# Edge-token vision tower with masked attention and soft mixture of experts

A Trainium2 kernel in raw Bass, and a series of changes to it. Each change is traced through the code, then its result is given.

The kernel takes 16 images of 256 by 256 in four groups of four; a device loop runs the first three groups and the last is written out again. Five engine streams are ordered only by explicit semaphores: the sync engine moves images, half-expert weights and results, and Pool splits each weight tile into a rounded part and a remainder in a ring of four slots. The tensor engine builds each split product from three matmuls in eight PSUM banks, the scalar engine does copies, exponentials and Gelu, and the vector engine forms remainders, maxima and sums. There are eight experts with J = 8 hidden tiles each, and weights are loaded half an expert at a time. Pool gives several semaphores a starting count, for example RING on `tile_free` and one on `eo_summed`, and the waits on them are raised to match.

## The inputs

The reference program's inputs, by name, type and shape:

~~~text
x: float32 [16, 3, 256, 256]
cls_tok: float32 [1, 1, 256]
L0_tok_scharr: float32 [2, 1, 3, 3]
L0_attn_WQ: float32 [256, 256]
L0_attn_WK: float32 [256, 256]
L0_attn_WV: float32 [256, 256]
L0_ffn_norm_gamma: float32 [256]
L0_ffn_slot_norm_gamma: float32 [256]
L0_ffn_slot_embeds: float32 [8, 128, 256]
L0_ffn_w1: float32 [8, 256, 1024]
L0_ffn_b1: float32 [8, 1024]
L0_ffn_w2: float32 [8, 1024, 256]
L0_ffn_b2: float32 [8, 256]
~~~

## The kernel

This version passes the check below. Parts that the changes do not touch are left out, as marked.

~~~python
import concourse.bass as bass
from concourse import mybir
from contextlib import ExitStack
def vit_tower(
    nc: bass.Bass,
    x: bass.AP,
    cls_tok: bass.AP,
    scharr: bass.AP,
    wq: bass.AP,
    wk: bass.AP,
    wv: bass.AP,
    norm_gamma: bass.AP,
    slot_norm_gamma: bass.AP,
    slot_embeds: bass.AP,
    w1: bass.AP,
    b1: bass.AP,
    w2: bass.AP,
    b2: bass.AP,
    out: bass.AP,
):
    f32 = mybir.dt.float32
    f32r = mybir.dt.float32r
    ALU = mybir.AluOpType
    ACT = mybir.ActivationFunctionType
    AX = mybir.AxisListType
    P = 128
    B = x.shape[0]
    CH = x.shape[1]
    D = x.shape[3]
    R = x.shape[2] // P
    C = D // P
    NQ = R * P
    NT = NQ + 2
    E, DH = b1.shape
    M = slot_embeds.shape[0] * slot_embeds.shape[1]
    G = 4
    NG = B // G
    J = DH // P
    W = G * P
    RING = 4
    GRAY_W = (0.2989, 0.587, 0.114)
    EPS = 1e-5
    SCALE = float(D) ** -0.5
    RMS = float(D) ** 0.5
    BIG = 1e30
    XW = D + 2
    ctx = ExitStack()
    with ctx:
        def sem(name):
            return ctx.enter_context(nc.semaphore(name))
        def keep(name, shape, dt=f32):
            return ctx.enter_context(nc.sbuf_tensor(name, shape, dt))
# ... lines 53 to 115 left out
        def phase(*specs):
            with ExitStack() as s:
                return [s.enter_context(nc.sbuf_tensor(n, sh, dt)) for n, sh, dt in specs]
# ... lines 119 to 151 left out
        ps = ctx.enter_context(nc.psum_tensor("ps", [P, 8 * 512], f32))
        def bank(k, n=1):
            return ps[:, 512 * k:512 * (k + n)]
        passed = sem("passed")
        const_loaded = sem("const_loaded")
        pool_setup = sem("pool_setup")
        masks_ready = sem("masks_ready")
# ... lines 159 to 202 left out
        cneg_ready = sem("cneg_ready")
        cexp_ready = sem("cexp_ready")
        lT_ready = sem("lT_ready")
        tneg_ready = sem("tneg_ready")
# ... lines 207 to 212 left out
        d3_copied = sem("d3_copied")
        slots_ready = sem("slots_ready")
        slots_rounded = sem("slots_rounded")
        slots_split = sem("slots_split")
        w_loaded = sem("w_loaded")
        b2_loaded = sem("b2_loaded")
        w_link = sem("w_link")
        w_split = sem("w_split")
        tile_free = sem("tile_free")
        hbank_free = sem("hbank_free")
        hidden_ready = sem("hidden_ready")
        hT_rounded = sem("hT_rounded")
        hT_split = sem("hT_split")
        eo_summed = sem("eo_summed")
        eo_rounded = sem("eo_rounded")
        eo_split = sem("eo_split")
        crinv_ready = sem("crinv_ready")
        cT_ready = sem("cT_ready")
        cT_rounded = sem("cT_rounded")
        cT_split = sem("cT_split")
        outT_ready = sem("outT_ready")
        outT_copied = sem("outT_copied")
        fin_ready = sem("fin_ready")
        fin_done = sem("fin_done")
        out_stored = sem("out_stored")
        fcls_ready = sem("fcls_ready")
        fcls_done = sem("fcls_done")
        cls_stored = sem("cls_stored")
        block = ctx.enter_context(nc.Block())
        def apart(eng):
            eng.sem_inc(passed, 1)
        def over_groups(eng, body):
            with eng.Fori(0, NG - 1) as g:
                body(g, False)
            body(NG - 1, True)
        @block.sync
        def _(sp):
            rows = lambda a: a.rearrange("(c p) n -> p c n", p=P)
            sp.dma_start(xrow[:, :, :], x[0].rearrange("c (p r) w -> p c (r w)", p=P)).then_inc(x_loaded, 16)
            sp.dma_start(taps[:, :], scharr.rearrange("k a y x -> a (k y x)").to_broadcast([P, 18]))\
              .then_inc(const_loaded, 16)
            sp.dma_start(clsrow[:, :], cls_tok[0].to_broadcast([P, D])).then_inc(const_loaded, 16)
            sp.dma_start(wq_n[:, :, :], rows(wq)).then_inc(const_loaded, 16)
            sp.dma_start(wk_n[:, :, :], rows(wk)).then_inc(const_loaded, 16)
            sp.dma_start(wv_n[:, :, :], rows(wv)).then_inc(const_loaded, 16)
            sp.dma_start(sn_n[:, :, :], slot_embeds.rearrange("e s d -> s e d")).then_inc(const_loaded, 16)
            sp.dma_start(b1_n[:, :], b1.rearrange("e (j p) -> (e j) p", p=P)).then_inc(const_loaded, 16)
            with nc.allow_non_contiguous_dma(reason="two columns of 128 scales"):
                sp.dma_start(gam[:, :], norm_gamma.rearrange("(c p) -> p c", p=P)).then_inc(const_loaded, 16)
                sp.dma_start(sgam[:, :], slot_norm_gamma.rearrange("(c p) -> p c", p=P))\
                  .then_inc(const_loaded, 16)
            def load_image(i):
                sp.wait_ge(gray_done, i)
                sp.dma_start(xrow[:, :, :], x[i].rearrange("c (p r) w -> p c (r w)", p=P))\
                  .then_inc(x_loaded, 16)
            def load_halo(i):
                sp.wait_ge(gray_done, i + 1)
                sp.dma_start(gray[1:113, 0, 1:D + 1], gray[0:112, R, 1:D + 1]).then_inc(halo_loaded, 16)
                sp.dma_start(gray[113:P, 0, 1:D + 1], gray[112:P - 1, R, 1:D + 1]).then_inc(halo_loaded, 16)
                sp.dma_start(gray[0:112, R + 1, 1:D + 1], gray[1:113, 1, 1:D + 1]).then_inc(halo_loaded, 16)
                sp.dma_start(gray[112:P - 1, R + 1, 1:D + 1], gray[113:P, 1, 1:D + 1])\
                  .then_inc(halo_loaded, 16)
            def load_half(g, e, half):
                q = (g * E + e) * 2 + half
                sp.wait_ge(w_split, q * J + 1)
                sp.dma_start(w1_in[:, :, :], w1[e].rearrange("(c p) h -> p c h", p=P)
                             [:, :, half * DH // 2:(half + 1) * DH // 2]).then_inc(w_loaded, 16)
                sp.dma_start(w2_in[:, :, :], w2[e].rearrange("(j p) d -> p j d", p=P)
                             [:, half * J // 2:(half + 1) * J // 2, :]).then_inc(w_loaded, 16)
            def load_b2(g, e):
                sp.wait_ge(eo_summed, g * E + e + 1)
                sp.dma_start(b2_b[:, :], b2[e].rearrange("(a d) -> a d", a=1).to_broadcast([P, D]))\
                  .then_inc(b2_loaded, 16)
            load_halo(0)
            for i in range(1, G):
                load_image(i)
                load_halo(i)
            def group(g, last):
                if last:
                    with sp.Fori(0, E) as e:
                        load_half(g, e, 0)
                        load_half(g, e, 1)
                        load_b2(g, e)
                else:
                    with sp.Fori(0, E // 2) as pair:
                        i = g * G + G + pair
                        load_half(g, pair * 2, 0)
                        load_image_next(g, pair, i)
                        load_half(g, pair * 2, 1)
                        load_b2(g, pair * 2)
                        load_halo(i)
                        load_half(g, pair * 2 + 1, 0)
                        load_half(g, pair * 2 + 1, 1)
                        load_b2(g, pair * 2 + 1)
                for b in range(G):
                    sp.wait_ge(fin_done, g * G + b + 1)
                    sp.dma_start(out[g * G + b, 1:1 + NQ, :].rearrange("(p r) d -> p r d", r=R),
                                 hres[:, b, :, :]).then_inc(out_stored, 16)
                sp.wait_ge(fcls_done, g + 1)
                apart(sp)
                sp.dma_start(out[bass.ds(g * G, G), 0, :], fcls[:, :]).then_inc(cls_stored, 16)
            def load_image_next(g, pair, i):
                sp.wait_ge(slots_split, (g + 1) * G * C)
                load_image(i)
            over_groups(sp, group)
            sp.wait_ge(out_stored, 16 * B + 1)
            sp.wait_ge(cls_stored, 16 * NG + 1)
        @block.gpsimd
        def _(pool):
            pool.sem_inc(tile_free, RING)
            pool.sem_inc(hbank_free, RING)
            pool.sem_inc(hT_split, 2)
            for s in (w_split, eo_summed, out_stored, cls_stored):
                pool.sem_inc(s, 1)
            nc.gpsimd.memset(ident[:, :], 0.0).then_inc(pool_setup, 1)
            nc.gpsimd.memset(upper[:, :, :], 0.0).then_inc(pool_setup, 1)
            pool.wait_ge(pool_setup, 2)
            nc.gpsimd.affine_select(out=ident[:, :], in_=ident[:, :], compare_op=ALU.not_equal, fill=1.0,
                                    base=0, pattern=[[-1, P]], channel_multiplier=1).then_inc(masks_ready, 1)
            for r in range(R):
                v = upper[:, r, 0:NQ].rearrange("p (a b) -> p a b", a=R)
                nc.gpsimd.affine_select(out=v, in_=v, compare_op=ALU.is_ge, fill=1.0, base=r,
                                        pattern=[[-1, R], [-R, P]], channel_multiplier=R)\
                  .then_inc(masks_ready, 1)
                nc.gpsimd.memset(upper[:, r, NT - 1:NT], 1.0).then_inc(masks_ready, 1)
            def split_tile(g, e, j):
                t = (g * E + e) * J + j
                q = (g * E + e) * 2 + j // (J // 2)
                k, jj = j % RING, j % (J // 2)
                if jj == 0:
                    pool.wait_ge(w_loaded, 32 * q + 32)
                pool.wait_ge(tile_free, t + 1)
                apart(pool)
                w1v = w1_in[:, :, jj * P:(jj + 1) * P]
                nc.gpsimd.tensor_copy(w1_hi[:, k, :, :], w1v).then_inc(w_link, 1)
                nc.gpsimd.tensor_copy(w2_hi[:, k, :], w2_in[:, jj, :]).then_inc(w_link, 1)
                pool.wait_ge(w_link, 2 * t + 2)
                nc.gpsimd.tensor_tensor(w1_lo[:, k, :, :], w1v, w1_hi[:, k, :, :].bitcast(f32), ALU.subtract)\
                  .then_inc(w_split, 1)
                nc.gpsimd.tensor_tensor(w2_lo[:, k, :], w2_in[:, jj, :], w2_hi[:, k, :].bitcast(f32),
                                        ALU.subtract).then_inc(w_split, 1)
            def group(g, last):
                pool.wait_ge(slots_split, (g + 1) * G * C)
                apart(pool)
                with pool.Fori(0, E) as e:
                    for j in range(J):
                        split_tile(g, e, j)
            over_groups(pool, group)
        @block.tensor
        def _(pe):
            def mm3(o, w_hi, w_lo, x_hi, x_lo, first, last, shared=False):
                nc.tensor.matmul(o, w_lo, x_hi, start=first, stop=False, skip_group_check=shared)
                nc.tensor.matmul(o, w_hi, x_lo, start=False, stop=False, skip_group_check=shared)
                return nc.tensor.matmul(o, w_hi, x_hi, start=False, stop=last, skip_group_check=shared)
            def transpose(o, i):
                return nc.tensor.transpose(o, i, ident[0:i.shape[0], 0:i.shape[0]])
            pe.wait_ge(const_loaded, 16 * 9)
            pe.wait_ge(masks_ready, 1)
            for ec in range(C):
# ... lines 372 to 424 left out
            def attn_xT(g, b):
                n = g * G + b
                pe.wait_ge(xhat_ready, n + 1)
                if b >= 2:
                    pe.wait_ge(xT_split, n - 1)
                for r in range(R):
                    for c in range(C):
                        m = transpose(bank(b % 2)[:, c * NQ + r * P:c * NQ + (r + 1) * P],
                                      xhat[:, b % 2, r, c * P:(c + 1) * P])
                m.then_inc(xT_ready, 1)
# ... lines 435 to 478 left out
            def disp_yT(g, b):
                n = g * G + b
                pe.wait_ge(y_ready, n + 1)
                if b >= 1:
                    pe.wait_ge(lsb_ready, n * R)
                for r in range(R):
                    for c in range(C):
                        m = transpose(bank(3)[:, c * NQ + r * P:c * NQ + (r + 1) * P],
                                      y[:, b % 2, r, c * P:(c + 1) * P])
                m.then_inc(yT_ready, 1)
# ... lines 489 to 507 left out
                                      lsb[:, r, e * P:(e + 1) * P])
                m.then_inc(lT_ready, 1)
            def disp_slots(g, b):
                n, k = g * G + b, b % 2
                pe.wait_ge(dT_scaled, n + 1)
                if b < G - 1:
                    pe.wait_ge(lsb_ready, n * R + 2 * R)
                for r in range(R):
                    for e in range(E):
                        m = transpose(bank(2 * r + e // 4)[:, e % 4 * P:(e % 4 + 1) * P],
                                      dT[:, e, r * P:(r + 1) * P])
                    m.then_inc(d_ready, 1)
                for e in range(E):
                    m = transpose(bank(4 + e // 4)[0:3, e % 4 * P:(e % 4 + 1) * P], dc3[:, e, :])
                m.then_inc(d3_ready, 1)
                pe.wait_ge(d_split, n * R + R)
                pe.wait_ge(y_split, n + 1)
                pe.wait_ge(d3_copied, n + 1)
                for c in (1, 0):
                    for half in range(2):
                        h = slice(half * 512, (half + 1) * 512)
                        for r in range(R):
                            mm3(bank(4 + 2 * c + half), y_hi[:, k, r, c * P:(c + 1) * P],
                                y_lo[:, k, r, c * P:(c + 1) * P], d_hi[:, r, h], d_lo[:, r, h], r == 0, False)
                        m = nc.tensor.matmul(bank(4 + 2 * c + half), ycls3[:, c * P:(c + 1) * P], d3[:, h],
                                             start=False, stop=True)
                    m.then_inc(slots_ready, 1)
            def hidden(g, e, j):
                t = (g * E + e) * J + j
                k = j % RING
                pe.wait_ge(w_split, 2 * t + 3)
                pe.wait_ge(hbank_free, t + 1)
                for c in range(C):
                    m = mm3(bank(k), w1_hi[:, k, c, :], w1_lo[:, k, c, :],
                            slot_hi[:, e, c * W:(c + 1) * W], slot_lo[:, e, c * W:(c + 1) * W],
                            c == 0, c == C - 1)
                m.then_inc(hidden_ready, 1)
            def expert_out(g, e, j):
                t = (g * E + e) * J + j
                k = j % RING
                pe.wait_ge(hT_split, t + 3)
                if j == 0:
                    pe.wait_ge(eo_summed, g * E + e + 1)
                for b in range(G):
                    o = bank(4 + b // 2)[:, b % 2 * D:(b % 2 + 1) * D]
                    m = mm3(o, hT_hi[:, k, b * P:(b + 1) * P], hT_lo[:, k, b * P:(b + 1) * P],
                            w2_hi[:, k, :], w2_lo[:, k, :], j == 0 and b % 2 == 0, j == J - 1, shared=True)
                m.then_inc(tile_free, 1)
            def comb_cT(g, b):
                n = g * G + b
                if b >= 1:
                    pe.wait_ge(cT_split, n * E // 2)
                for e in range(E):
                    for r in range(R):
                        m = transpose(bank(e // 2)[:, e % 2 * NQ + r * P:e % 2 * NQ + (r + 1) * P],
                                      cexp[:, b, r, e * P:(e + 1) * P])
                    if e % 2:
                        m.then_inc(cT_ready, 1)
            def comb_out(g, b):
                n = g * G + b
                if b == 0:
                    pe.wait_ge(crinv_ready, g + 1)
                    pe.wait_ge(eo_split, (g + 1) * E)
                pe.wait_ge(cT_split, (n + 1) * E // 2)
                if b >= 1:
                    pe.wait_ge(outT_copied, n * C)
                for c in range(C):
                    for e in range(E):
                        o = b * D + c * P
                        m = mm3(bank(4 + c)[:, 0:NT], slot_hi[:, e, o:o + P], slot_lo[:, e, o:o + P],
                                cT_hi[:, b % 2, e, :], cT_lo[:, b % 2, e, :], e == 0, e == E - 1)
                    m.then_inc(outT_ready, 1)
            def comb_fin(g, b):
                n = g * G + b
                pe.wait_ge(outT_copied, n * C + C)
                if b >= 1:
                    pe.wait_ge(fin_done, n)
                for r in range(R):
                    for c in range(C):
                        m = transpose(bank(6)[:, r * D + c * P:r * D + (c + 1) * P],
                                      oT[:, b % 2, c, r * P:(r + 1) * P])
                m.then_inc(fin_ready, 1)
# ... lines 590 to 637 left out
        def _(act):
            copy = lambda o, i, **k: nc.scalar.activation(o, i, ACT.Copy, **k)
            act.wait_ge(const_loaded, 16 * 9)
            for e in range(E):
                nc.scalar.activation(junk[:, 0:D], sn_n[:, e, :], ACT.Square, accum_out=ssq[:, e:e + 1])\
                  .then_inc(square_link, 1)
                act.wait_ge(square_link, e + 1)
            act.sem_inc(act_setup, 1)
            nc.scalar.activation(snorm[:, :], ssq[:, :], ACT.Sqrt).then_inc(act_setup, 1)
            act.wait_ge(halo_zero, 2)
# ... lines 648 to 673 left out
            def gray_start(i):
                act.wait_ge(x_loaded, 16 * i + 16)
                act.wait_ge(edge_done, i)
                copy(acc0[:, :, :], xrow[:, 0, :].rearrange("p (r w) -> p r w", r=R), scale=GRAY_W[0])\
                    .then_inc(gray_first, 1)
            for i in range(G):
                gray_start(i)
            def attn_front(g, b):
                n, k = g * G + b, b % 2
                act.wait_ge(xT_ready, n + 1)
                if b >= 2:
                    act.wait_ge(scores_ready, n - 1)
                copy(xT_hi[:, k, :, 0:NQ], bank(k).rearrange("p (c n) -> p c n", c=C)).then_inc(xT_rounded, 1)
# ... lines 687 to 697 left out
            def attn_exp(g, b):
                n, k = g * G + b, b % 2
                act.wait_ge(negm_ready, n + 1)
                if b >= 2:
                    act.wait_ge(pT_ready, n - 1)
                    act.wait_ge(h_ready, n - 1)
                for r in range(R):
                    m = nc.scalar.activation(prob[:, k, r, :], sm[:, r, :], ACT.Exp, bias=negm[:, r:r + 1],
                                             accum_out=asum[:, k, r:r + 1])
                m.then_inc(prob_ready, 1)
            def attn_pT(g, b):
                n = g * G + b
                act.wait_ge(pT_ready, n + 1)
                if b >= 1:
                    act.wait_ge(attn_ready, n)
                copy(pT_hi[:, :, :], bank(6).rearrange("p (r n) -> p r n", r=R)).then_inc(pT_rounded, 1)
            def disp_y(g, b):
                n, k = g * G + b, b % 2
                act.wait_ge(y_ready, n + 1)
                if b >= 2:
                    act.wait_ge(slots_ready, (n - 1) * C)
                copy(y_hi[:, k, :, :], y[:, k, :, :]).then_inc(y_rounded, 1)
                act.wait_ge(yT_ready, n + 1)
                if b >= 1:
                    act.wait_ge(logits_ready, n * R)
                copy(yT_hi[:, :, :], bank(3).rearrange("p (c n) -> p c n", c=C)).then_inc(yT_rounded, 1)
            def disp_lsb(g, b):
                n = g * G + b
                if b >= 1:
                    act.wait_ge(lT_ready, n)
                    act.wait_ge(cexp_ready, n * R)
                for r in range(R):
                    act.wait_ge(logits_ready, n * R + r + 1)
                    copy(lsb[:, r, :], bank(2 * r, 2)).then_inc(lsb_ready, 1)
            def disp_cexp(g, b):
                n = g * G + b
                for r in range(R):
                    act.wait_ge(cneg_ready, n * R + r + 1)
                    nc.scalar.activation(cexp[:, b, r, :], lsb[:, r, :], ACT.Exp, bias=cneg[:, r:r + 1],
                                         accum_out=csum[:, b * R + r:b * R + r + 1]).then_inc(cexp_ready, 1)
            def disp_dT(g, b):
                n = g * G + b
                act.wait_ge(tneg_ready, n + 1)
                if b >= 1:
                    act.wait_ge(d_ready, n * R)
                for e in range(E):
                    nc.scalar.activation(dT[:, e, :], bank(4 + e // 2)[:, e % 2 * NQ:(e % 2 + 1) * NQ], ACT.Exp,
                                         bias=tneg[:, e:e + 1], accum_out=dsum[:, e:e + 1])
                nc.scalar.activation(ecls[:, :], tdl[:, :], ACT.Exp).then_inc(dT_exp, 1)
            def disp_d(g, b):
                n = g * G + b
                for r in range(R):
                    act.wait_ge(d_ready, n * R + r + 1)
                    if b >= 1:
                        act.wait_ge(slots_ready, n * C)
                    copy(d_hi[:, r, :], bank(2 * r, 2)).then_inc(d_rounded, 1)
                act.wait_ge(d3_ready, n + 1)
                copy(d3[:, :], ps[0:3, 512 * 4:512 * 6]).then_inc(d3_copied, 1)
            def slot_view(t, b, c):
                return t[:, :, c * W + b * P:c * W + (b + 1) * P]
            def disp_slots(g, b):
                n = g * G + b
                for k, c in enumerate((1, 0)):
                    act.wait_ge(slots_ready, n * C + k + 1)
                    copy(slot_view(slot_hi, b, c), bank(4 + 2 * c, 2).rearrange("p (e m) -> p e m", e=E),
                         scale=gam[:, c:c + 1]).then_inc(slots_rounded, 1)
            def gelu(g, e, j):
                t = (g * E + e) * J + j
                k = j % RING
                act.wait_ge(hidden_ready, t + 1)
                act.wait_ge(hT_split, t + 1)
                nc.scalar.activation(act_g[:, j % 2, :], bank(k), ACT.Gelu, bias=b1T[:, bass.ds(e * J + j, 1)])\
                  .then_inc(hbank_free, 1)
                act.wait_ge(hbank_free, t + 1 + RING)
                act.wait_ge(tile_free, t + 1)
                copy(hT_hi[:, k, :], act_g[:, j % 2, :]).then_inc(hT_rounded, 1)
            def expert_hi(g, e):
                act.wait_ge(eo_summed, g * E + e + 2)
                copy(slot_hi[:, e, :], eo_f[:, :]).then_inc(eo_rounded, 1)
            def comb_cT(g, b):
                n = g * G + b
                for k in range(E // 2):
                    act.wait_ge(cT_ready, n * E // 2 + k + 1)
                    if b >= 2:
                        act.wait_ge(outT_ready, (n - 1) * C)
                    copy(cT_hi[:, b % 2, 2 * k:2 * k + 2, 0:NQ],
                         bank(k).rearrange("p (e n) -> p e n", e=2)).then_inc(cT_rounded, 1)
            def comb_oT(g, b):
                n = g * G + b
                for c in range(C):
                    act.wait_ge(outT_ready, n * C + c + 1)
                    if b >= 2:
                        act.wait_ge(fin_ready, n - 1)
                    copy(ocls[:, c, b:b + 1], bank(4 + c)[:, NQ:NQ + 1])
                    copy(oT[:, b % 2, c, :], bank(4 + c)[:, 0:NT]).then_inc(outT_copied, 1)
            def group(g, last):
                act.wait_ge(ve1_ready, g + 1)
                nc.scalar.activation(sd1[:, :], ve1[:, :], ACT.Sqrt).then_inc(sd1_ready, 1)
                attn_front(g, 0)
                for b in range(G):
                    if b < G - 1:
                        attn_front(g, b + 1)
                    attn_mid(g, b)
                    if b >= 1:
                        attn_pT(g, b - 1)
                    attn_exp(g, b)
                attn_pT(g, G - 1)
                act.wait_ge(ve2_ready, g + 1)
# ... lines 806 to 820 left out
                def expert(e, pair, odd):
                    for j in range(J):
                        gelu(g, e, j)
                        if pair is not None and not odd and j == 0:
                            act.wait_ge(halo_zero, 4 + g)
                            gray_start(g * G + G + pair)
                    expert_hi(g, e)
# ... lines 828 to 841 left out
        def _(dve):
            STT = nc.vector.scalar_tensor_tensor
            f = lambda t: t.bitcast(f32)
            def lo(o, value, hi):
                return nc.vector.tensor_tensor(o, value, f(hi), ALU.subtract)
            class Link:
                def __init__(self, s, base):
                    self.s, self.base, self.n = s, base, 0
                def __call__(self, ins):
                    self.n += 1
                    ins.then_inc(self.s, 1)
                    dve.wait_ge(self.s, self.base + self.n)
# ... lines 854 to 858 left out
            nc.vector.memset(ccls_lo[:, :, :].bitcast(f32), 0.0)
            dve.wait_ge(const_loaded, 16 * 9)
            dve.wait_ge(masks_ready, 1 + 2 * R)
            link(nc.vector.tensor_scalar(taps[:, :], taps[:, :], 0.5, None, ALU.mult))
# ... lines 863 to 923 left out
            SETUP_LINKS = link.n
            T_LINKS = 24
            def gray_rest(i, link):
                dve.wait_ge(gray_first, i + 1)
                link(STT(acc0[:, :, :], xrow[:, 1, :].rearrange("p (r w) -> p r w", r=R), GRAY_W[1],
                         acc0[:, :, :], ALU.mult, ALU.add))
                STT(gray[:, 1:R + 1, 1:D + 1], xrow[:, 2, :].rearrange("p (r w) -> p r w", r=R), GRAY_W[2],
                    acc0[:, :, :], ALU.mult, ALU.add).then_inc(gray_done, 1)
# ... lines 932 to 944 left out
            def edge_sum(b, link):
                for acc in (acc0, acc1):
                    m = STT(acc[:, :, :], acc[:, :, :], -1.0, acc[:, :, :], ALU.mult, ALU.max)
                link(m)
                link(nc.vector.tensor_tensor(edge[:, b, :, :], acc1[:, :, :], acc0[:, :, :], ALU.add))
            def edge_stats(b, link):
                for r in range(R):
                    link(nc.vector.bn_stats(st1[:, r, :], edge[:, b, r, :]))
                apart(dve)
                for r in range(R):
                    m = nc.vector.bn_aggr(mv1_b[:, r, :], st1[:, r, :])
                link(m)
                nc.vector.tensor_copy(mv1[:, bass.ds(b * R, R), :], mv1_b[:, :, :]).then_inc(edge_done, 1)
            for i in range(G):
# ... lines 959 to 964 left out
                for _ in range(T_LINKS - link.n):
                    dve.sem_inc(token_link, 1)
            A_LINKS = 80
            def attn_xhat(g, b, link):
                n = g * G + b
                if b >= 2:
                    dve.wait_ge(xT_ready, n - 1)
                for r in range(R):
                    q = b * R + r
                    m = nc.vector.tensor_scalar(xhat[:, b % 2, r, :], edge[:, b, r, :], mv1[:, q, 0:1],
                                                rstd1[:, q:q + 1], ALU.subtract, ALU.mult)
                m.then_inc(xhat_ready, 1)
            def attn_front(g, b):
                n, k = g * G + b, b % 2
                dve.wait_ge(xT_rounded, n + 1)
                lo(xT_lo[:, k, :, 0:NQ], bank(k).rearrange("p (c n) -> p c n", c=C), xT_hi[:, k, :, 0:NQ])\
                    .then_inc(xT_split, 1)
            def attn_mid(g, b, link):
                n, k = g * G + b, b % 2
                dve.wait_ge(g_rounded, n + 1)
                STT(g_lo[:, :, :], bank(2).rearrange("p (c n) -> p c n", c=C), SCALE, f(g_hi[:, :, :]),
                    ALU.mult, ALU.subtract).then_inc(g_split, 1)
                dve.wait_ge(v_rounded, n + 1)
                lo(v_lo[:, k, :, :], bank(3).rearrange("p (r n) -> p r n", r=R), v_hi[:, k, :, :])\
                    .then_inc(v_split, 1)
            def attn_mask(g, b, link):
                n = g * G + b
                dve.wait_ge(scores_ready, n + 1)
                s = bank(4, 2).rearrange("p (r n) -> p r n", r=R)[:, :, 0:NT]
                link(STT(masked[:, :, :], s, 0.0, upper[:, :, :], ALU.is_equal, ALU.max))
                if b >= 1:
                    dve.wait_ge(prob_ready, n)
                STT(sm[:, :, :], masked[:, :, :], -BIG, s, ALU.mult, ALU.add).then_inc(scores_masked, 1)
                dve.wait_ge(scores_masked, n + 1)
                link(nc.vector.reduce_max(mx[:, :], sm[:, :, :], axis=AX.X))
                nc.vector.tensor_scalar(negm[:, :], mx[:, :], -1.0, BIG / 10, ALU.mult, ALU.min)\
                  .then_inc(negm_ready, 1)
            def attn_pT(g, b):
                dve.wait_ge(pT_rounded, g * G + b + 1)
                lo(pT_lo[:, :, :], bank(6).rearrange("p (r n) -> p r n", r=R), pT_hi[:, :, :]).then_inc(pT_split, 1)
            def attn_res(g, b, link):
                n, k = g * G + b, b % 2
                if b == 0:
                    dve.wait_ge(out_stored, 16 * G * g + 1)
                dve.wait_ge(prob_ready, n + 1)
                link(nc.vector.reciprocal(arinv[:, :], asum[:, k, :]))
                dve.wait_ge(attn_ready, n + 1)
                for r in range(R):
                    m = STT(osum[:, r, :], vcls_b[:, :], prob[:, k, r, NQ:NQ + 1], bank(7)[:, r * D:(r + 1) * D],
                            ALU.mult, ALU.add)
                link(m)
                for r in range(R):
                    m = STT(hres[:, b, r, :], osum[:, r, :], arinv[:, r:r + 1], edge[:, b, r, :],
                            ALU.mult, ALU.add)
                m.then_inc(h_ready, 1)
                dve.wait_ge(h_ready, n + 1)
                for r in range(R):
                    m = nc.vector.bn_stats(st2[:, r, :], hres[:, b, r, :])
                link(m)
                apart(dve)
                for r in range(R):
                    m = nc.vector.bn_aggr(mv2[:, b * R + r, :], st2[:, r, :])
                link(m)
            L_LINKS = 80
            def disp_y(g, b, link):
                n, k = g * G + b, b % 2
                if b >= 2:
                    dve.wait_ge(yT_ready, n - 1)
                for r in range(R):
                    q = b * R + r
                    m = nc.vector.tensor_scalar(y[:, k, r, :], hres[:, b, r, :], mv2[:, q, 0:1], s2[:, q:q + 1],
                                                ALU.subtract, ALU.mult)
                m.then_inc(y_ready, 1)
            def disp_split_y(g, b):
                n, k = g * G + b, b % 2
                dve.wait_ge(y_rounded, n + 1)
                lo(y_lo[:, k, :, :], y[:, k, :, :], y_hi[:, k, :, :]).then_inc(y_split, 1)
                dve.wait_ge(yT_rounded, n + 1)
                lo(yT_lo[:, :, :], bank(3).rearrange("p (c n) -> p c n", c=C), yT_hi[:, :, :])\
                    .then_inc(yT_split, 1)
            def disp_max(g, b, link):
                n = g * G + b
                for r in range(R):
                    dve.wait_ge(lsb_ready, n * R + r + 1)
                    if b >= 1:
                        dve.wait_ge(cexp_ready, n * R)
                    link(nc.vector.reduce_max(cmx[:, r:r + 1], lsb[:, r, :], axis=AX.X))
                    nc.vector.tensor_scalar(cneg[:, r:r + 1], cmx[:, r:r + 1], -1.0, None, ALU.mult)\
                      .then_inc(cneg_ready, 1)
            def disp_maxT(g, b, link):
                n = g * G + b
                dve.wait_ge(lT_ready, n + 1)
                link(nc.vector.reduce_max(tmx[:, :], bank(4, 4).rearrange("p (e n) -> p e n", e=E), axis=AX.X))
                link(nc.vector.tensor_tensor(tmc[:, :], tmx[:, :], lclsT[:, :], ALU.max))
                nc.vector.tensor_tensor(tdl[:, :], lclsT[:, :], tmc[:, :], ALU.subtract)
                nc.vector.tensor_scalar(tneg[:, :], tmc[:, :], -1.0, None, ALU.mult).then_inc(tneg_ready, 1)
# ... lines 1061 to 1073 left out
            def disp_d(g, b):
                n = g * G + b
                for r in range(R):
                    dve.wait_ge(d_rounded, n * R + r + 1)
                    lo(d_lo[:, r, :], bank(2 * r, 2), d_hi[:, r, :]).then_inc(d_split, 1)
            def slot_view(t, b, c):
                return t[:, :, c * W + b * P:c * W + (b + 1) * P]
            def disp_slots(g, b):
                n = g * G + b
                for k, c in enumerate((1, 0)):
                    dve.wait_ge(slots_rounded, n * C + k + 1)
                    STT(slot_view(slot_lo, b, c), bank(4 + 2 * c, 2).rearrange("p (e m) -> p e m", e=E),
                        gam[:, c:c + 1], f(slot_view(slot_hi, b, c)), ALU.mult, ALU.subtract)\
                        .then_inc(slots_split, 1)
            def split_hidden(g, e, j):
                t = (g * E + e) * J + j
                dve.wait_ge(hT_rounded, t + 1)
                lo(hT_lo[:, j % RING, :], act_g[:, j % 2, :], hT_hi[:, j % RING, :]).then_inc(hT_split, 1)
            def expert_sum(g, e):
                dve.wait_ge(tile_free, (g * E + e + 1) * J + RING)
                dve.wait_ge(b2_loaded, 16 * (g * E + e) + 16)
                o = bank(4, 2).rearrange("p (b d) -> p b d", b=G)
                nc.vector.tensor_tensor(eo_f[:, :].rearrange("p (b d) -> p b d", b=G), o,
                                        b2_b[:, :].rearrange("p (a d) -> p a d", a=1).to_broadcast([P, G, D]),
                                        ALU.add).then_inc(eo_summed, 1)
            def expert_lo(g, e):
                dve.wait_ge(eo_rounded, g * E + e + 1)
                lo(slot_lo[:, e, :], eo_f[:, :], slot_hi[:, e, :]).then_inc(eo_split, 1)
            def comb_cT(g, b):
                n = g * G + b
                for k in range(E // 2):
                    dve.wait_ge(cT_rounded, n * E // 2 + k + 1)
                    lo(cT_lo[:, b % 2, 2 * k:2 * k + 2, 0:NQ], bank(k).rearrange("p (e n) -> p e n", e=2),
                       cT_hi[:, b % 2, 2 * k:2 * k + 2, 0:NQ]).then_inc(cT_split, 1)
            def comb_fin(g, b):
                n = g * G + b
                dve.wait_ge(fin_ready, n + 1)
                for r in range(R):
                    q = b * R + r
                    m = STT(hres[:, b, r, :], bank(6)[:, r * D:(r + 1) * D], crinv[:, q:q + 1], hres[:, b, r, :],
                            ALU.mult, ALU.add)
                m.then_inc(fin_done, 1)
            def group(g, last):
# ... lines 1117 to 1148 left out
                for _ in range(A_LINKS - link.n):
                    dve.sem_inc(attn_link, 1)
                link = Link(disp_link, SETUP_LINKS + g * L_LINKS)
                disp_y(g, 0, link)
# ... lines 1153 to 1167 left out
                for _ in range(L_LINKS - link.n):
                    dve.sem_inc(disp_link, 1)
                if last:
                    with dve.Fori(0, E) as e:
# ... lines 1172 to 1175 left out
                else:
# ... lines 1177 to 1179 left out
                    with dve.Fori(0, E // 2) as pair:
                        i = g * G + G + pair
                        link = Link(token_link, i * T_LINKS)
                        for odd in range(2):
                            e = pair * 2 + odd
                            for j in range(J):
                                split_hidden(g, e, j)
                                step = odd * J + j
                                if step == 1:
                                    gray_rest(i, link)
                                if 4 <= step < 13:
                                    conv_tap(i, step - 4, link)
                                if step == 13:
                                    edge_sum(pair, link)
                                if step == 14:
                                    edge_stats(pair, link)
                            expert_sum(g, e)
                            expert_lo(g, e)
                        for _ in range(T_LINKS - link.n):
                            dve.sem_inc(token_link, 1)
                for k in range(2):
                    nc.vector.tensor_copy(cT_hi[:, k, :, NQ:NT], ccls_hi[:, :, :])
                    nc.vector.tensor_copy(cT_lo[:, k, :, NQ:NT], ccls_lo[:, :, :])
                nc.vector.reciprocal(crinv[:, :], csum[:, :]).then_inc(crinv_ready, 1)
                dve.wait_ge(crinv_ready, g + 1)
                comb_cT(g, 0)
                for b in range(G):
                    if b < G - 1:
                        comb_cT(g, b + 1)
                    if b >= 1:
                        comb_fin(g, b - 1)
                comb_fin(g, G - 1)
                dve.wait_ge(fcls_ready, g + 1)
                dve.wait_ge(cls_stored, 16 * g + 1)
                STT(fcls[:, :], ps[0:G, 512 * 7:512 * 7 + D], rcls[0:G, :], hcls_b[0:G, :], ALU.mult, ALU.add)\
                    .then_inc(fcls_done, 1)
            over_groups(dve, group)
_INS = ['x', 'cls_tok', 'L0_tok_scharr', 'L0_attn_WQ', 'L0_attn_WK', 'L0_attn_WV', 'L0_ffn_norm_gamma',
        'L0_ffn_slot_norm_gamma', 'L0_ffn_slot_embeds', 'L0_ffn_w1', 'L0_ffn_b1', 'L0_ffn_w2', 'L0_ffn_b2']
_OUTS = [((16, 257, 256), 'float32')]
def kernel(**inputs):
    import numpy as _np
    import concourse.bacc as _bacc
    from concourse import mybir as _mybir
    from concourse.bass_utils import run_bass_kernel_spmd as _run
    nc = _bacc.Bacc("TRN2", target_bir_lowering=False, num_devices=1)
    arrays, args = {}, []
    for name in _INS:
        a = _np.ascontiguousarray(inputs[name])
        arrays[f"in_{name}_dram"] = a
        args.append(nc.dram_tensor(f"in_{name}_dram", a.shape, _mybir.dt.from_np(a.dtype), kind="ExternalInput").ap())
    for i, (shape, dtype) in enumerate(_OUTS):
        dt = _mybir.dt.from_np(_np.dtype(dtype))
        args.append(nc.dram_tensor(f"out_{i}_dram", shape, dt, kind="ExternalOutput").ap())
    vit_tower(nc, *args)
    r = _run(nc, [arrays], core_ids=[0])
    got = tuple(r.results[0][f"out_{i}_dram"] for i in range(len(_OUTS)))
    return got[0]
~~~

## The check

Each version is built for the chip and then run in the instruction-level simulator with its race detector on. The run must end, and the outputs must be finite and agree with the reference within bounds. A version can fail by a data race (a PSUM bank conflict among them), a semaphore race, a deadlock, NaN or inf, wrong values, a read of memory that it has not written, or a refusal by the build. The simulator fills memory that was never written with NaN and refuses most reads of bytes that still belong to an earlier tile.

## Change 1, to the kernel above

~~~diff
--- before.py
+++ after.py
@@ -274,13 +274,13 @@
                   .then_inc(halo_loaded, 16)
             def load_half(g, e, half):
                 q = (g * E + e) * 2 + half
-                sp.wait_ge(w_split, q * J + 1)
+                sp.wait_ge(w_split, q * J)
                 sp.dma_start(w1_in[:, :, :], w1[e].rearrange("(c p) h -> p c h", p=P)
                              [:, :, half * DH // 2:(half + 1) * DH // 2]).then_inc(w_loaded, 16)
                 sp.dma_start(w2_in[:, :, :], w2[e].rearrange("(j p) d -> p j d", p=P)
                              [:, half * J // 2:(half + 1) * J // 2, :]).then_inc(w_loaded, 16)
             def load_b2(g, e):
-                sp.wait_ge(eo_summed, g * E + e + 1)
+                sp.wait_ge(eo_summed, g * E + e)
                 sp.dma_start(b2_b[:, :], b2[e].rearrange("(a d) -> a d", a=1).to_broadcast([P, D]))\
                   .then_inc(b2_loaded, 16)
             load_halo(0)
@@ -315,15 +315,13 @@
                 sp.wait_ge(slots_split, (g + 1) * G * C)
                 load_image(i)
             over_groups(sp, group)
-            sp.wait_ge(out_stored, 16 * B + 1)
-            sp.wait_ge(cls_stored, 16 * NG + 1)
+            sp.wait_ge(out_stored, 16 * B)
+            sp.wait_ge(cls_stored, 16 * NG)
         @block.gpsimd
         def _(pool):
             pool.sem_inc(tile_free, RING)
             pool.sem_inc(hbank_free, RING)
             pool.sem_inc(hT_split, 2)
-            for s in (w_split, eo_summed, out_stored, cls_stored):
-                pool.sem_inc(s, 1)
             nc.gpsimd.memset(ident[:, :], 0.0).then_inc(pool_setup, 1)
             nc.gpsimd.memset(upper[:, :, :], 0.0).then_inc(pool_setup, 1)
             pool.wait_ge(pool_setup, 2)
@@ -535,7 +533,7 @@
             def hidden(g, e, j):
                 t = (g * E + e) * J + j
                 k = j % RING
-                pe.wait_ge(w_split, 2 * t + 3)
+                pe.wait_ge(w_split, 2 * t + 2)
                 pe.wait_ge(hbank_free, t + 1)
                 for c in range(C):
                     m = mm3(bank(k), w1_hi[:, k, c, :], w1_lo[:, k, c, :],
@@ -547,7 +545,7 @@
                 k = j % RING
                 pe.wait_ge(hT_split, t + 3)
                 if j == 0:
-                    pe.wait_ge(eo_summed, g * E + e + 1)
+                    pe.wait_ge(eo_summed, g * E + e)
                 for b in range(G):
                     o = bank(4 + b // 2)[:, b % 2 * D:(b % 2 + 1) * D]
                     m = mm3(o, hT_hi[:, k, b * P:(b + 1) * P], hT_lo[:, k, b * P:(b + 1) * P],
@@ -772,7 +770,7 @@
                 act.wait_ge(tile_free, t + 1)
                 copy(hT_hi[:, k, :], act_g[:, j % 2, :]).then_inc(hT_rounded, 1)
             def expert_hi(g, e):
-                act.wait_ge(eo_summed, g * E + e + 2)
+                act.wait_ge(eo_summed, g * E + e + 1)
                 copy(slot_hi[:, e, :], eo_f[:, :]).then_inc(eo_rounded, 1)
             def comb_cT(g, b):
                 n = g * G + b
@@ -1005,7 +1003,7 @@
             def attn_res(g, b, link):
                 n, k = g * G + b, b % 2
                 if b == 0:
-                    dve.wait_ge(out_stored, 16 * G * g + 1)
+                    dve.wait_ge(out_stored, 16 * G * g)
                 dve.wait_ge(prob_ready, n + 1)
                 link(nc.vector.reciprocal(arinv[:, :], asum[:, k, :]))
                 dve.wait_ge(attn_ready, n + 1)
@@ -1210,7 +1208,7 @@
                         comb_fin(g, b - 1)
                 comb_fin(g, G - 1)
                 dve.wait_ge(fcls_ready, g + 1)
-                dve.wait_ge(cls_stored, 16 * g + 1)
+                dve.wait_ge(cls_stored, 16 * g)
                 STT(fcls[:, :], ps[0:G, 512 * 7:512 * 7 + D], rcls[0:G, :], hcls_b[0:G, :], ALU.mult, ALU.add)\
                     .then_inc(fcls_done, 1)
             over_groups(dve, group)
~~~

The change removes the initial increments of w_split, eo_summed, out_stored and cls_stored from the Pool stream and lowers the printed waits on these semaphores by one. Two things are to be checked: whether each lowered wait still stands for the same completed work as before, and whether waits whose threshold is zero on the first pass, as in load_half and attn_res, are accepted and guard nothing that needs guarding.

`w_split` is awaited in `load_half` and `hidden`, `eo_summed` in `load_b2`, `expert_out` and `expert_hi`, and `out_stored` and `cls_stored` each at the end of the sync stream and once on the vector engine. The diff lowers all nine waits by one, and each count starts one lower. `load_half` at `q * J` still means two subtractions for each of the J / 2 tiles in q halves. `expert_hi` at `g * E + e + 1` still includes expert e's own sum, and `16 * B` is the full 256 of 16 stores.

Five thresholds are zero on the first pass, and a count of zero meets them at once; `act.wait_ge(edge_done, i)` already does this with i = 0. The removed increments stood ahead of Pool's first `memset`, so they followed no engine's work. At that point no split has read `w1_in`, no sum has read `b2_b`, and no store has read `hres` or `fcls`. Banks 4 and 5 are covered for `expert_out` by `hT_split`, which follows `slots_split` through Pool, `w_split` and `hidden`.

Verdict: it passes the check.

Result: the version passed the check.

## Change 2, to the kernel above

~~~diff
--- before.py
+++ after.py
@@ -315,8 +315,8 @@
                 sp.wait_ge(slots_split, (g + 1) * G * C)
                 load_image(i)
             over_groups(sp, group)
-            sp.wait_ge(out_stored, 16 * B + 1)
-            sp.wait_ge(cls_stored, 16 * NG + 1)
+            sp.wait_ge(out_stored, 16 * B)
+            sp.wait_ge(cls_stored, 16 * NG)
         @block.gpsimd
         def _(pool):
             pool.sem_inc(tile_free, RING)
~~~

The change lowers the sync engine's two closing waits, on out_stored and cls_stored, by one each, and keeps the initial increments of both semaphores. Two things are to be checked: whether out_stored at 16 * B means that every store from hres has fully landed, and whether cls_stored at 16 * NG means that the last store from fcls has fully landed.

`pool.sem_inc(s, 1)` starts `out_stored` at 1, and 16 stores add 16 each, so the final value is 257. The closing wait asks for 256. At group 3 `attn_res` has waited for 193, which is all of the first twelve stores, so the missing increment belongs to one of the last four. Each store runs over 128 partitions and so over 16 DMA engines. The Trainium skill, in "DMA: Bandwidth & Descriptors", states that each engine posts its +1 after its own data and that completion is not FIFO per issuing engine. The value 256 can therefore be reached with one engine's share of some store from `hres` still on its way, and it does not say which.

`cls_stored` starts at 1 and gains 16 from each of NG = 4 stores, ending at 65, while its wait asks for 64. The last store from `fcls` can likewise lack one engine. The `out_stored` wait stands first in the sync stream, so it is met first: it can pass part-way through the last stores.

Verdict: it fails with a semaphore race.

Result: the version failed with a semaphore race.

~~~text
SemaphoreRace: SP (I-322) waits for semaphore $182 out_stored >= 256, which can be met part-way through SP (I-311) (incremented it to 209), SP (I-313) (incremented it to 225), SP (I-315) (incremented it to 241), SP (I-317) (incremented it to 257): on hardware the wait may pass before all of it has landed.
~~~

## Change 3, to the kernel above

~~~diff
--- before.py
+++ after.py
@@ -280,7 +280,7 @@
                 sp.dma_start(w2_in[:, :, :], w2[e].rearrange("(j p) d -> p j d", p=P)
                              [:, half * J // 2:(half + 1) * J // 2, :]).then_inc(w_loaded, 16)
             def load_b2(g, e):
-                sp.wait_ge(eo_summed, g * E + e + 1)
+                sp.wait_ge(eo_summed, g * E + e)
                 sp.dma_start(b2_b[:, :], b2[e].rearrange("(a d) -> a d", a=1).to_broadcast([P, D]))\
                   .then_inc(b2_loaded, 16)
             load_halo(0)
~~~

The change lowers by one the eo_summed count for which load_b2 waits before it loads the next bias into b2_b, and keeps the initial increment. Two things are to be checked: whether expert_sum has finished reading b2_b for the previous expert before load_b2 overwrites it, and whether b2_loaded at expert_sum's threshold means that b2_b holds that expert's bias in full.

`eo_summed` starts at 1 and each `expert_sum` adds one. `load_b2(0, 1)` now waits for 1, which the starting increment alone meets. What remains is the sync stream's other waits. `load_half` for q = 3 needs `w_split` at 25, so tiles 0 to 11 are split. Tile 11 needed `tile_free` at 12, of which RING = 4 are initial, so `expert_out` has finished tiles 0 to 7. Tile 7 needed `hT_split` at 10, its own `split_hidden`. On the vector engine `expert_sum(0, 0)` comes after that split. `load_halo` adds only `gray_done`, from step 1 of the same pair. The chain stops short of the sum, so the DMA writes `b2_b` while `expert_sum` may still read it.

`expert_sum` for the first expert waits for `b2_loaded` at 16. Nothing now holds the second load behind that sum, so increments of two loads can share the count, and 16 no longer means one whole bias. That fault arises only from the early second load, whose write into `b2_b` already races with the read.

Verdict: it fails with a data race.

Result: the version failed with a data race.

~~~text
RaceCondition: Single-core race (core 0)
WRITE(b2_b) without proper synchronization with prior op READ(b2_b) which is DVE instruction #398, but this WRITE is only synchronized with DVE instructions through #395. The current op is SDMA packets on HWDGE queue of SP (qSPDynamicHW) engines 0,1,2,3,4,5,6,7,8,9,10,11,12,13,14,15 (#43 on engine 0).
Prior Instruction I-5884 : DVE TensorTensor wait:S[b2_loaded]>=R[DVE_tmp_5881] out=[dt.float32@eo_f_set:[[1024, 128], [1, 1024]]] in=[dt.float32@ps_set+2048:[[4096, 128], [1, 1024]], dt.float32@b2_b_set:[[256, 128], [0, 4], [1, 256]]] op=AluOpType.add  update:S[eo_summed]++1
[cut]
~~~
